# A change to a kernel

A Trainium2 kernel in raw Bass. Each change is traced through the code before it is run; then its result is given, and at the end why.

## The inputs

From the reference program:

~~~python
kernel_name = 'mk_xattn_seq_d1_seqx_r4_954da3'
~~~

The reference program's inputs, by name, type and shape:

~~~text
x: float32 [16, 112, 1024]
ctx_4096: float32 [16, 375, 1024]
L0_xattn_Wq: float32 [1024, 1024]
L0_xattn_Aq: float32 [1024, 16]
L0_xattn_Bq: float32 [16, 1024]
L0_xattn_Wk: float32 [1024, 256]
L0_xattn_Ak: float32 [1024, 16]
L0_xattn_Bk: float32 [16, 256]
L0_xattn_Wv: float32 [1024, 256]
L0_xattn_Av: float32 [1024, 16]
L0_xattn_Bv: float32 [16, 256]
L0_xattn_Wo: float32 [1024, 1024]
L0_xattn_Ao: float32 [1024, 16]
L0_xattn_Bo: float32 [16, 1024]
~~~

## The kernel

This version passes the check below. Parts that the changes do not touch are left out, as marked.

~~~python
from contextlib import ExitStack
import concourse.bass as bass
from concourse import mybir
ALU = mybir.AluOpType
ACT = mybir.ActivationFunctionType
AX = mybir.AxisListType
F32 = mybir.dt.float32
F32R = mybir.dt.float32r
B, NQ, H = 16, 112, 1024
NT = 375
NH, NKV, HD = 32, 8, 32
R = 16
LORA = 32.0 / 16.0
P = 128
KC = H // P
HALVES = 2
JH = NKV // HALVES
RH = NH // NKV
QH = RH * NQ
KVW = NKV * HD
TC = 3
TR = NT // TC
NTE = NT + 1
QG = 4
GROUPS = B // QG
QS = 4
CTX_ROWS = (slice(0, 112), slice(112, 125))
SM = 1.0 / float(HD) ** 0.5
ROWS = B * NQ
OT = ROWS // P
BANK = 512
WBLK = H
assert TR * TC == NT and QH <= BANK and OT * P == ROWS and GROUPS * QG == B
STK = 3 * HD
NS = TC * JH
SUMS = 2 * JH
NN = JH * RH
STM = STK + 1
NAT = 0
STB = 2
TURN = 3
VA, VB = 4, 5
CTX = 6
DEN = 7
S_IN_DEN = (1, 3, 5, 7, 9, 11)
FOLD = 2
DENSE = 4
OUT = (6, 4)
EARLY = [(0, 0, VA), (1, 0, VB), (0, 1, TURN), (1, 1, VA), (2, 0, VB), (2, 1, TURN)]
EARLY_TILES = 3
LAST_PIECE = [2, 3, 5]
O_TURN = (1, 2)
O_FOLDS = {(1, 4): 0, (1, 6): 1, (2, 0): 2, (2, 2): 3, (2, 4): 4, (2, 6): 5, (3, 0): 6, (3, 2): 7}
WO_KEEP = 7
LEFT_FROM = 4
PLAN = sorted(
    [("S", i, 0.01 + 0.065 * i) for i in range(TC * JH)]
    + [("A", 0, 0.005), ("D", 0, 0.005), ("P", 0, 0.815)]
    + [("I", 0, 0.35), ("J", 0, 0.45)]
    + [("N", i, 0.02 + 0.045 * i) for i in range(JH * RH)] + [("M", 0, 0.805)]
    + [(f"{kind}0", j, 0.53 + 0.045 * j) for kind in "EF" for j in range(JH)]
    + [(f"{kind}1", j, 0.82) for kind in "EF" for j in range(JH)],
    key=lambda item: item[2])
LATE_M = 0.825
COST = {"S": QH, "P": 16 * QH, "N": NTE, "M": 2 * NQ, "V": 3 * KVW, "T": 2 * NT, "K": 2.7 * NTE,
        "O": 3 * BANK}
LAG = 3
EXTRA = {"U": [("X", 0, 0.35), ("Y", 0, 0.5)], "O0": [("X", 1, 0.35), ("Y", 1, 0.4)],
         "O1": [("X", 2, 0.2), ("Y", 2, 0.6)], "O2": [("X", 3, 0.2), ("Y", 3, 0.45)]}
def half_order(h, has):
    dense = []
    if h == 0:
        for k in range(KC):
            dense += [("V", t, k) for t in range(TC) if "V" in has]
            dense += [("T", k - LAG, 0)] if "T" in has and k >= LAG else []
    if h == 1:
        for k in range(KC):
            dense += [("K", 0, k)] if "K" in has else []
            dense += [("T", KC - LAG + k // 2, 0)] if "T" in has and k % 2 == 0 and k // 2 < LAG else []
        dense += [("K", 1, k) for k in range(KC) if "K" in has]
    for n in range(HALVES + 1):
        if f"O{n}" in has:
            dense += [("O", p, k) for p in (2 * n, 2 * n + 1) for k in range(KC)]
    need = {"S": "A", "P": "A", "D": "D", "A": "D", "I": "G", "J": "G", "N": "N", "M": "N",
            "E0": "K", "F0": "K", "E1": "K", "F1": "K"}
    plan = [item for item in PLAN if need[item[0]] in has]
    if "K" in has:
        plan = [item if item[0] != "M" else ("M", 0, LATE_M) for item in plan]
    plan = sorted(plan + [item for name in EXTRA if name in has for item in EXTRA[name]], key=lambda item: item[2])
    order, at = [], 0
    total = sum(COST.get(piece[0], 0) for piece in dense + plan)
    for piece in dense:
        while plan and plan[0][2] * total <= at:
            order.append((plan[0][0], plan[0][1], 0))
            at += COST.get(plan.pop(0)[0], 0)
        order.append(piece)
        at += COST[piece[0]]
        if piece[0] == "K" and piece[2] == KC - 1:
            early = [item for item in order if item[0] in (f"E{piece[1]}", f"F{piece[1]}")]
            order = [item for item in order if item not in early] + early
    order += [(kind, i, 0) for kind, i, _ in plan]
    for half in range(HALVES if "K" in has else 0):
        assert order.index(("K", half, KC - 1)) < order.index((f"E{half}", 0, 0))
    return order + [("E", 0, 0)]
def score_bank(i):
    return DEN if i in S_IN_DEN else STB
def natural_banks(b, h):
    return (NAT, NAT + 1, VB) if h == 1 and b < B - 2 else (NAT, NAT + 1)
def at_least(eng, sem, n):
    if not isinstance(n, int) or n > 0:
        eng.wait_ge(sem, n)
def xattn_kernel(nc, x, ctxt, Wq, Aq, Bq, Wk, Ak, Bk, Wv, Av, Bv, Wo, Ao, Bo, out):
    stack = ExitStack()
    with stack:
        base = (nc.sbuf_base + 31) // 32 * 32
        limit = nc.sbuf_usable_end
        top = [base]
        def region(size):
            at = top[0]
            top[0] += (size + 31) // 32 * 32
            assert top[0] <= limit, (top[0], limit)
            return at
        def place(name, shape, dt, at):
            n = 4
            for s in shape[1:]:
                n *= s
            return nc.alloc_sbuf_tensor_at(name, shape, dt, offset=at), at + (n + 31) // 32 * 32
        r_small = region(512 + 128 + 128 + 2 * NQ * 4 + 512)
        r_ab = region(2 * 4 * H)
        r_w = region(2 * KC * H * 4)
        r_kv = region(4 * KC * KVW * 4)
        r_ct = region(2 * KC * QG * NQ * 4)
        r_cin = region(TC * H * 4)
        r_ks = region(2 * NKV * NTE * 4)
        r_v = region(2 * TC * KVW * 4)
        r_x = region(QG * H * 4 + 2 * QG * QH * 4)
        at = r_small
        ident, at = place("ident", [P, P], F32, at)
        ones, at = place("ones", [TR, HD], F32, at)
        maxima, at = place("maxima", [NQ, HALVES, JH * RH], F32, at)
        neg_max, at = place("neg_max", [JH * RH, HALVES, NQ], F32R, at)
        a_in, at = place("a_in", [P, KC, R], F32, at)
        a_dup, at = place("a_dup", [P, KC, 4, 32], F32, r_ab)
        b_in, at = place("b_in", [P, H], F32, at)
        wq_hi, at = place("wq_hi", [P, KC, H], F32R, r_w)
        wq_lo, at = place("wq_lo", [P, KC, H], F32R, at)
        at = r_w
        qst = [None, None]
        for par in range(2):
            qst[par], at = place(f"q_stack{par}", [P, NKV, QH], F32R, at)
        probs, at = place("probs", [TR, TC, JH, QH], F32, at)
        prob_sum, at = place("prob_sum", [TR, JH, QH], F32, at)
        den_sb, at = place("denominators", [P, QH], F32, at)
        den_rows, at = place("den_rows", [NH, NQ], F32, at)
        inv_rows, at = place("inv_rows", [NH, NQ], F32, at)
        attn = [None, None]
        for h in range(HALVES):
            attn[h], at = place(f"attn{h}", [P, RH, NQ], F32, at)
        assert at <= r_kv
        wk_hi, at = place("wk_hi", [P, KC, KVW], F32R, r_kv)
        wk_lo, at = place("wk_lo", [P, KC, KVW], F32R, at)
        wv_hi, at = place("wv_hi", [P, KC, KVW], F32R, at)
# ... lines 163 to 166 left out
        ct_lo, at = place("ct_lo", [P, KC, NTE], F32R, r_ct + KC * QG * NQ * 4)
        ctx_in, at = place("ctx_in", [TR, TC, H], F32, r_cin)
        wo1, at = [None, None], r_kv
        for hl in range(2):
# ... lines 171 to 179 left out
        assert at <= top[0]
        kst, v_sb = [None, None], [None, None]
        at = r_ks
        for par in range(2):
            kst[par], at = place(f"k_stack{par}", [P, NKV, NTE], F32R, at)
        at = r_v
        for par in range(2):
            v_sb[par], at = place(f"v{par}", [TR, TC, KVW], F32, at)
        x_in, at = place("x_in", [NQ, QG, H], F32, r_x)
        qev_hi, at = place("q_out_hi", [P, QG, RH, NQ], F32R, at)
        qev_lo, at = place("q_out_lo", [P, QG, RH, NQ], F32R, at)
        def staging(tag, at):
            raw = [None, None]
            wsum = [None, None]
            for par in range(2):
                raw[par], at = place(f"w_raw{tag}{par}", [P, WBLK], F32, at)
                wsum[par], at = place(f"w_sum{tag}{par}", [P, WBLK], F32, at)
            a_st, at = place(f"a_stack{tag}", [P, KC, P], F32R, at)
            b_st, at = place(f"b_stack{tag}", [P, H], F32R, at)
            return raw, wsum, a_st, b_st, at
        raw1, wsum1, ast1, bst1, at = staging("_qkv", r_ks)
        assert at <= r_x
# ... lines 202 to 216 left out
        ps = stack.enter_context(nc.psum_tensor("ps", [P, 8, BANK], F32))
        q_scr = nc.dram_tensor("q_scratch", [2, B, HALVES, P, QH], F32, kind="Internal").ap()
        wo_scr = nc.dram_tensor("wo_scratch", [2, KC, P, H], F32, kind="Internal").ap()
        at_scr = nc.dram_tensor("attn_scratch", [P, KC, ROWS], F32, kind="Internal").ap()
        den_scr = nc.dram_tensor("den_scratch", [NH, ROWS], F32, kind="Internal").ap()
        inv_scr = nc.dram_tensor("inv_scratch", [NH, ROWS], F32, kind="Internal").ap()
        def sem(name):
            return stack.enter_context(nc.semaphore(name))
# ... lines 225 to 254 left out
        k_hi_set = sem("k_hi_set")
        k_lo_set = sem("k_lo_set")
        k_in = [[sem(f"k_in{h}{par}") for par in range(2)] for h in range(HALVES)]
        v_done = sem("v_done")
        v_set = sem("v_set")
        q_in = [[sem(f"q_in{h}{par}") for par in range(2)] for h in range(HALVES)]
        nat_done = sem("nat_done")
# ... lines 262 to 277 left out
        wo_stored = [sem("wo_stored0"), sem("wo_stored1")]
        wo0_in = sem("wo_left_in")
        wo1_in = [sem(f"wo_right_in{n}") for n in range(KC // 2)]
        at_in = [sem("at_in0"), sem("at_in1")]
        res_in = [sem("res_in0"), sem("res_in1")]
        inv_in = [sem("inv_in0"), sem("inv_in1")]
        at_normal = sem("at_normal")
        at_hi_set = sem("at_hi_set")
        at_lo_set = sem("at_lo_set")
        o_done = sem("o_done")
        o_added = sem("o_added")
        out_stored = [sem("out_stored0"), sem("out_stored1")]
        block = stack.enter_context(nc.Block())
        x_rows = x.rearrange("b q n -> (b q) n")
        out_rows = out.rearrange("b q n -> (b q) n")
        def ct_bank(b, k):
            return NAT + k % 2 if isinstance(b, int) and b == 0 else TURN
        def q_bank(g, c):
            first = isinstance(g, int) and g == 0 and c in (2, 3)
            return CTX + c % 2 if first else DENSE + c % 2
        def natural(w):
            return w.rearrange("(k p) n -> k p n", p=P)
        W_ALL = [
            (Wq, Aq, Bq, H), (Wk, Ak, Bk, KVW), (Wv, Av, Bv, KVW), (Wo, Ao, Bo, H),
        ]
        W_O = 3
        FIRST_BLOCK = [0, KC, KC + 2, KC + 4, 2 * KC + 4]
        QKV_BLOCKS = FIRST_BLOCK[W_O]
        A_LOADS = [16, 32, 48, 48 + 16 * NKV]
        B_LOADS = [16 * 4 * (w + 1) for w in range(4)]
        RAW_LOADS = []
        for g in range(FIRST_BLOCK[4]):
            before = RAW_LOADS[g - 2] if g >= 2 else 0
            RAW_LOADS.append(before + 16 * (JH if g >= QKV_BLOCKS else 1))
        def lo_by_pool(g):
            return int(g % 2 == 1 and not KC <= g < QKV_BLOCKS)
        def lo_count(g):
            return sum(lo_by_pool(n) == lo_by_pool(g) for n in range(g + 1))
        def wait_lo(eng, g):
            eng.wait_ge(w_lo[lo_by_pool(g)], lo_count(g))
        def wait_qkv(eng):
            wait_lo(eng, QKV_BLOCKS - 1)
            wait_lo(eng, KC - 1)
        def w_block(w, n):
            if w == 0:
                return wq_hi[:, n, :], wq_lo[:, n, :]
            if w == W_O:
                return raw1[n % 2][:, :].bitcast(F32R), wsum1[n % 2][:, :].bitcast(F32R)
            hi, lo = (wk_hi, wk_lo) if w == 1 else (wv_hi, wv_lo)
            return (t[:, 4 * n:4 * n + 4, :].rearrange("p k n -> p (k n)") for t in (hi, lo))
        def run_steps(eng, step, second_queries):
            full = ({"A", "D", "V", "T", "N", "Q"}, {"A", "D", "G", "T", "K", "C", "N", "Q"})
            step(-1, 0, (set(), {"K"}))
            second_queries()
            step(-1, 1, ({"V", "T", "N"}, {"T", "K", "C", "N"}))
            step(0, 0, (full[0] - {"D"}, full[1] - {"G"}))
            for pair in range((B - 4) // 2):
                step(pair, 1, full)
                step(pair, 2, full)
            step(B // 2 - 2, 1, (full[0] | {"L"}, full[1] - {"C"}))
            step(B // 2 - 1, 0, ({"A", "D", "V", "N", "U"}, {"A", "D", "G", "N", "O0"}))
            step(B // 2 - 1, 1, ({"A", "D", "O1"}, {"A", "D", "G", "O2"}))
        def store_den(eng, n, b, h):
            eng.wait_ge(den_copied, n + 1)
            rows = den_scr.rearrange("(j h r) n -> h j r n", j=JH, h=HALVES)
            eng.dma_start(rows[h, :, :, bass.ds(b * NQ, NQ)],
                          den_sb[0:P:HD, :].rearrange("j (r q) -> j r q", r=RH)).then_inc(den_stored, 16)
        def load_den(eng, b):
            eng.dma_start(den_rows[:, :], den_scr[:, bass.ds(b * NQ, NQ)]).then_inc(den_in, 16)
        def store_inv(eng, b):
            eng.wait_ge(inv_set, b + 1)
            eng.dma_start(inv_scr[:, bass.ds(b * NQ, NQ)], inv_rows[:, :]).then_inc(inv_stored, 16)
        def added(t):
            return LAST_PIECE[t] + 1 if t < EARLY_TILES else 2 * t + 2
        def load_residual(eng, t):
            at_least(eng, out_stored[t % 2], 16 * (t // 2))
            eng.dma_start(res[t % 2][:, :], x_rows[t * P:(t + 1) * P, :]).then_inc(res_in[t % 2], 16)
        def store_tile(eng, t):
            eng.wait_ge(o_added, added(t))
            eng.dma_start(out_rows[t * P:(t + 1) * P, :], res[t % 2][:, :]).then_inc(out_stored[t % 2], 16)
        @block.sync
        def _(sp):
            def load_ab(w):
                W, A, Bm, width = W_ALL[w]
                if w:
                    sp.wait_ge(a_placed, w)
                if w == W_O:
                    heads = A.rearrange("(g r d) e -> g d r e", g=NKV, r=RH)
                    for g in range(NKV):
                        half, j = g // JH, g % JH
                        sp.dma_start(a_in[j * HD:(j + 1) * HD, half * RH:(half + 1) * RH, :], heads[g]
                                     ).then_inc(a_loaded, 16)
                else:
                    sp.dma_start(a_in[:, :, :], A.rearrange("(k p) r -> p k r", p=P)).then_inc(a_loaded, 16)
                if w:
                    sp.wait_ge(b_lo, w)
                else:
                    sp.wait_ge(zeroed, 1)
                for quad in range(4):
                    sp.dma_start(b_in[32 * quad:32 * quad + R, 0:width], Bm).then_inc(b_loaded, 16)
            def load_raw(w, n):
                W = W_ALL[w][0]
                g = FIRST_BLOCK[w] + n
                raw = raw1
                if w == W_O and n >= 2:
                    sp.wait_ge(wo_stored[n % 2], 32 * (n // 2))
                elif g >= 2:
                    sp.wait_ge(w_summed, g - 1)
                if w == W_O:
                    half, r = n // RH, n % RH
# ... lines 388 to 396 left out
            def load_x(g):
                for half in range(2):
                    load_x_half(g, half)
            def load_x_half(g, half):
                cols = slice(half * H // 2, (half + 1) * H // 2)
                sp.dma_start(x_in[:, :, cols], x[bass.ds(g * QG, QG), :, cols].rearrange("b q n -> q b n")
                             ).then_inc(x_loaded[half], 16)
            def load_ctx(b):
                tokens = ctxt[bass.ds(b, 1), :, :].rearrange("b (t p) n -> p (b t) n", p=TR)
                for rows in CTX_ROWS:
                    sp.dma_start(ctx_in[rows, :, :], tokens[rows, :, :]).then_inc(ctx_loaded, 16)
# ... lines 408 to 417 left out
            def store_q(g, n):
                half, r0 = n // 2, 2 * (n % 2)
                sp.wait_ge(q_lo_set, g * 2 * RH + 2 * (n + 1))
                for hl, t in ((0, qev_hi), (1, qev_lo)):
                    sp.dma_start(q_scr[hl, bass.ds(g * QG, QG), half, :, r0 * NQ:(r0 + 2) * NQ]
                                 .rearrange("b p n -> p b n"),
                                 t[:, :, r0:r0 + 2, :].bitcast(F32).rearrange("p b r q -> p b (r q)")
                                 ).then_inc(q_stored[n % 2], 16)
            def store_wo(n):
                wait_lo(sp, QKV_BLOCKS + n)
                for hl, t in enumerate((raw1, wsum1)):
                    sp.dma_start(wo_scr[hl, n, :, :], t[n % 2][:, :]).then_inc(wo_stored[n % 2], 16)
            def rows_q(g, n):
                if (g, 2 * n) in O_FOLDS:
                    block = O_FOLDS[g, 2 * n]
                    store_wo(block)
                    if block + 2 < KC:
                        load_raw(W_O, block + 2)
                store_q(g, n)
            def next_x(g):
                sp.wait_ge(xt_turned, (g + 1) * KC)
                load_x(g + 1)
# ... lines 440 to 458 left out
            def load_q(pair, off, h):
                b = 2 * pair + off
                for n, hl in enumerate((0, 1, 0)):
                    sp.dma_start(qst[off % 2][32 * n:32 * n + HD, h * JH:(h + 1) * JH, :].bitcast(F32),
                                 q_scr[hl, bass.ds(b, 1), h, :, :].rearrange("b (j d) n -> d (b j) n", d=HD)
                                 ).then_inc(q_in[h][off % 2], 16)
            def twin_k(b, half):
                sp.wait_ge(k_hi_set, NKV * b + (half + 1) * JH)
                heads = slice(half * JH, (half + 1) * JH)
                sp.dma_start(kst[b % 2][HD:2 * HD, heads, :].bitcast(F32), kst[b % 2][0:HD, heads, :].bitcast(F32)
                             ).then_inc(k_in[half][b % 2], 16)
# ... lines 470 to 475 left out
            def second_queries():
                sp.wait_ge(q_done, GROUPS * 2 * RH)
                load_q(0, 1, 0)
                load_q(0, 1, 1)
                for par in range(2):
                    sp.wait_ge(q_stored[par], GROUPS * QS // 2 * 32)
            def store_attn(b, h):
                sp.wait_ge(attn_set, 2 * b + h + 1)
                sp.dma_start(at_scr[:, h * RH:(h + 1) * RH, bass.ds(b * NQ, NQ)], attn[h][:, :, :]
                             ).then_inc(attn_stored[h], 16)
            def load_inv(t, par):
                for j in range(JH):
                    sp.dma_start(inv[par][j * HD:(j + 1) * HD, :, :],
                                 inv_scr[j * KC:(j + 1) * KC, bass.ds(t * P, P)].partition_broadcast(HD)
                                 ).then_inc(inv_in[par], 16)
            def load_attn(t):
                load_rows(t)
                load_inv(t, t % 2)
            def load_rows(t):
                last = min((t * P + P - 1) // NQ + 1, B)
                for h in range(HALVES):
                    sp.wait_ge(attn_stored[h], 16 * last)
                sp.wait_ge(inv_stored, 16 * last)
                at_least(sp, at_lo_set, t - 1)
                sp.dma_start(at_raw[t % 2][:, :, :], at_scr[:, :, t * P:(t + 1) * P]).then_inc(at_in[t % 2], 16)
            def load_left(k):
                for hl in range(2):
                    to = wo0[hl][:, k, :] if k < WO_KEEP else wo0_end[hl][:, :]
                    sp.dma_start(to.bitcast(F32), wo_scr[hl, k, :, 0:BANK]).then_inc(wo0_in, 16)
            def load_right(hl):
                for n in range(KC // 2):
                    sp.dma_start(wo1[hl][:, 2 * n:2 * n + 2, :].bitcast(F32),
                                 wo_scr[hl, 2 * n:2 * n + 2, :, BANK:H].rearrange("k p n -> p k n")
                                 ).then_inc(wo1_in[n], 16)
            def step(pair, off, has):
                b = 2 * pair + off
                for h in range(HALVES):
                    for kind, i, k in half_order(h, has[h]):
                        if kind == "A":
                            store_attn(b - 1 + h, 1 - h)
                        elif kind == "D":
                            if "G" in has[h]:
                                at_least(sp, den_stored, 16 * 2 * b)
                            store_den(sp, 2 * b + h - 1, b - 1 + h, 1 - h)
                            if "G" in has[h]:
                                load_den(sp, b - 1)
                        elif kind == "J":
                            store_inv(sp, b - 1)
                        elif kind == "F0" and i == JH - 1:
                            twin_k(b + 2, 0)
                            if "C" in has[h]:
                                sp.wait_ge(ct_turned, (b + 3) * KC)
                                load_ctx(b + 3)
                        elif kind == "F1" and i == JH - 1:
                            twin_k(b + 2, 1)
                        elif kind == "M":
                            sp.wait_ge(m_neg, 2 * (b + 1) + h + 1)
                            sp.dma_start(qst[(off + 1) % 2][STK:STM, h * JH:(h + 1) * JH, :].bitcast(F32)
                                         .rearrange("p j (r q) -> p (j r) q", r=RH),
                                         neg_max[:, h, :].bitcast(F32)).then_inc(m_in[h], 16)
                        elif kind == "S" and i == 5 and h == 0 and LEFT_FROM <= b < LEFT_FROM + KC:
                            load_left(b - LEFT_FROM)
                        elif kind == "S" and i == 5 and "L" in has[h]:
                            load_rows(0)
                            load_inv(0, 0)
                        elif kind == "S" and i == 0 and "U" in has[h]:
                            sp.wait_ge(ct_turned, B * KC)
                            load_rows(1)
                            sp.wait_ge(k_done, 2 * B)
                            load_right(0)
                        elif kind == "S" and i == 0 and "O0" in has[h]:
                            sp.wait_ge(v_done, 2 * B)
                            load_inv(1, 1)
                            load_residual(sp, 0)
                            load_right(1)
                            load_attn(2)
                        elif kind == "S" and i == NS - 1 and "O0" in has[h]:
                            sp.wait_ge(st_done, NS * 2 * (B - 1))
                            load_residual(sp, 1)
                        elif kind == "S" and i == 1 and "O1" in has[h]:
                            load_attn(3)
                        elif kind == "S" and i == 1 and "O2" in has[h]:
                            for t in range(2):
                                store_tile(sp, t)
                                load_residual(sp, t + 2)
                            load_attn(4)
                        elif kind == "E" and "Q" in has[h]:
                            sp.wait_ge(st_done, NS * (2 * b + h + 1))
                            load_q(pair, off + 2, h)
            run_steps(sp, step, second_queries)
            store_attn(B - 1, 1)
            store_den(sp, 2 * B - 1, B - 1, 1)
# ... lines 568 to 576 left out
        def _(pool):
            def pool_lo(w, n):
                g = FIRST_BLOCK[w] + n
                pool.wait_ge(w_hi, g + 1)
                hi, lo = w_block(w, n)
                pool.tensor_tensor(lo, wsum1[g % 2][:, :], hi, ALU.subtract
                                   ).then_inc(w_lo[1], 1)
# ... lines 584 to 599 left out
            for par, t in enumerate((ct_hi, ct_lo)):
                pool.memset(t[:, :, NT:NTE].bitcast(F32), 0.0).then_inc(ones_row, 1)
                pool.wait_ge(ones_row, par + 3)
            def step(pair, off, has):
                b = 2 * pair + off
                for h in range(HALVES):
                    n = 2 * b + h
                    for kind, i, k in half_order(h, has[h]):
                        if kind == "S" and JH <= i < 2 * JH:
                            j = i - JH
                            if j == 0:
                                at_least(pool, den_done, n)
                            pool.wait_ge(exp_done, NS * n + i + 1)
                            pool.tensor_tensor(prob_sum[:, j, :], probs[:, 0, j, :], probs[:, 1, j, :], ALU.add
                                               ).then_inc(psum_added, 1)
                        elif kind == "S" and i >= 2 * JH:
                            j = i - 2 * JH
                            pool.wait_ge(psum_added, SUMS * n + j + 1)
                            pool.wait_ge(exp_done, NS * n + i + 1)
                            pool.tensor_tensor(prob_sum[:, j, :], prob_sum[:, j, :], probs[:, 2, j, :], ALU.add
                                               ).then_inc(psum_added, 1)
            run_steps(pool, step, lambda: None)
        @block.tensor
        def _(pe):
            pe.wait_ge(ident_set, 3)
            def mm3(dst, l_hi, l_lo, r_hi, r_lo, start, stop):
                pe.matmul(dst, l_hi, r_hi, start=start, stop=False)
                pe.matmul(dst, l_hi, r_lo, start=False, stop=False)
                return pe.matmul(dst, l_lo, r_hi, start=False, stop=stop)
            def turn_a(w, bank):
                if w:
                    pe.wait_ge(w_summed, FIRST_BLOCK[w])
                pe.wait_ge(a_placed, w + 1)
                for k in range(KC):
                    mm = pe.transpose(ps[:, bank + k // 4, (k % 4) * P:(k % 4 + 1) * P],
                                      a_dup[:, k, :, :].rearrange("p a r -> p (a r)"), ident[:, :])
                mm.then_inc(a_turned, 1)
# ... lines 637 to 654 left out
            def turn_x(g, k):
                if k in (0, KC // 2):
                    pe.wait_ge(x_loaded[k // (KC // 2)], 16 * g + 16)
                at_least(pe, xt_lo_set, g * KC + k - 1)
                for b in range(QG):
                    mm = pe.transpose(ps[:, NAT + k % 2, b * NQ:(b + 1) * NQ], x_in[:, b, k * P:(k + 1) * P],
                                      ident[0:NQ, 0:NQ])
                mm.then_inc(xt_turned, 1)
            def q_piece(g, c, k):
                cols = slice(c * P, (c + 1) * P)
                return mm3(ps[:, q_bank(g, c), 0:QG * NQ], wq_hi[:, k, cols], wq_lo[:, k, cols],
                           xt_hi[:, k, :], xt_lo[:, k, :], k == 0, k == KC - 1)
            def q_chunk(g, c, after={}):
# ... lines 668 to 686 left out
            def turn_ctx(b, k):
# ... lines 688 to 690 left out
                if bank != TURN:
                    at_least(pe, ct_lo_set, k - 1)
                elif k == 0:
                    pe.wait_ge(k_lo_set, NKV * b)
                else:
                    pe.wait_ge(ct_lo_set, b * KC + k)
                for t in range(TC):
                    mm = pe.transpose(ps[:, bank, t * TR:(t + 1) * TR], ctx_in[:, t, k * P:(k + 1) * P],
                                      ident[0:TR, 0:TR])
                mm.then_inc(ct_turned, 1)
            def q_first(k):
                wait_lo(pe, k)
                pe.wait_ge(xt_lo_set, k + 1)
                for c in range(4):
                    mm = q_piece(0, c, k)
                    if k == KC - 1:
                        mm.then_inc(q_done, 1)
            turn_a(0, FOLD)
            for k in range(KC):
                turn_x(0, k)
                fold(0, k, FOLD)
                if k >= 2:
                    q_first(k - 2)
            q_first(KC - 2)
            q_first(KC - 1)
            turn_a(1, FOLD)
            q_chunk(0, 4)
            fold(1, 0, FOLD)
            q_chunk(0, 5, {4: lambda: fold(1, 1, FOLD)})
            q_chunk(0, 6, {4: lambda: turn_a(2, FOLD)})
            q_chunk(0, 7, {0: lambda: fold(2, 0, FOLD), 5: lambda: fold(2, 1, FOLD)})
            pe.wait_ge(q_lo_set, 2 * RH - 1)
            for g in range(1, GROUPS):
                for c in range(2 * RH):
                    if (g, c) == O_TURN:
                        q_chunk(g, c, {KC // 2: lambda: turn_a(W_O, FOLD)})
                    elif (g, c) in O_FOLDS:
                        q_chunk(g, c, {KC // 2: lambda n=O_FOLDS[g, c]: fold(W_O, n, FOLD)})
                    else:
                        q_chunk(g, c)
                if g < GROUPS - 1:
                    pe.wait_ge(q_lo_set, g * 2 * RH + 2 * RH - 1)
            pe.wait_ge(q_lo_set, GROUPS * 2 * RH - 1)
            wait_qkv(pe)
            pe.wait_ge(ones_row, 4)
            def step(pair, off, has):
                b = 2 * pair + off
                cur, nxt = off % 2, (off + 1) % 2
                for h in range(HALVES):
                    n = 2 * b + h
                    m = 2 * (b + 1) + h
                    for kind, i, k in half_order(h, has[h]):
                        if kind == "V":
                            if k == 0 and i == 0:
                                at_least(pe, k_lo_set, NKV * (b + 1) + JH)
                            dst = ps[0:TR, VA + i // 2, (i % 2) * KVW:(i % 2 + 1) * KVW]
                            rows = slice(i * TR, (i + 1) * TR)
                            pe.matmul(dst, ct_hi[:, k, rows], wv_hi[:, k, :], start=(k == 0 and i != 1), stop=False,
                                      skip_group_check=True)
                            pe.matmul(dst, ct_hi[:, k, rows], wv_lo[:, k, :], start=False, stop=False,
                                      skip_group_check=True)
                            mm = pe.matmul(dst, ct_lo[:, k, rows], wv_hi[:, k, :], start=False,
                                           stop=(k == KC - 1), skip_group_check=True)
                            if k == KC - 1 and i >= 1:
                                mm.then_inc(v_done, 1)
                        elif kind == "T":
                            turn_ctx(b + 2, i)
                        elif kind == "K":
                            if k == 0:
                                at_least(pe, v_set, 2 * (b + 1) + 2)
                                if i == 1:
                                    pe.wait_ge(ct_lo_set, (b + 3) * KC)
                            if i == 0:
                                pe.wait_ge(ct_lo_set, (b + 2) * KC + k + 1)
                            cols = slice(i * P, (i + 1) * P)
                            mm = mm3(ps[:, (VA, TURN)[i], 0:NTE], wk_hi[:, k, cols], wk_lo[:, k, cols],
                                     ct_hi[:, k, :], ct_lo[:, k, :], k == 0, k == KC - 1)
                            if k == KC - 1:
                                mm.then_inc(k_done, 1)
                        elif kind == "S":
                            if i == 0:
                                pe.wait_ge(m_in[h], 16 * (b + 1))
                            same = [s for s in range(i) if score_bank(s) == score_bank(i)]
                            if i == 0:
                                at_least(pe, exp_done, NS * n - 1)
                            elif i == S_IN_DEN[0]:
                                at_least(pe, den_copied, n)
                            else:
                                pe.wait_ge(exp_done, NS * n + same[-1] + 1)
                            g, c = h * JH + i % JH, i // JH
                            pe.matmul(ps[0:TR, score_bank(i), 0:QH], kst[cur][0:STM, g, c * TR:(c + 1) * TR],
                                      qst[cur][0:STM, g, :], start=True, stop=True).then_inc(st_done, 1)
                        elif kind == "N":
                            banks = natural_banks(b, h)
                            if i == 0:
                                pe.wait_ge(q_in[h][nxt], 48 * (pair + (off + 1) // 2 + 1))
                                pe.wait_ge(k_in[h][nxt], 16 * (pair + (off + 1) // 2 + 1))
                                pe.wait_ge(k_lo_set, JH * (m + 1))
                            if len(banks) == 3 and i == 2:
                                pe.wait_ge(v_set, 2 * (b + 1) + 2)
                            if i == 1 - h:
                                at_least(pe, m_neg, m)
                            if m > 0 or i >= len(banks):
                                at_least(pe, max_done, NN * m + i + 1 - len(banks))
                            g, rr = h * JH + i // RH, i % RH
                            mm = pe.matmul(ps[0:NQ, banks[i % len(banks)], 0:NTE], qst[nxt][0:STK, g, rr * NQ:(rr + 1) * NQ],
                                           kst[nxt][0:STK, g, :], start=True, stop=True)
                            mm.then_inc(nat_done, 1)
                        elif kind == "M":
                            pe.wait_ge(max_done, NN * (m + 1))
                            pe.transpose(ps[0:JH * RH, NAT + h, 0:NQ], maxima[:, h, :], ident[0:NQ, 0:NQ]
                                         ).then_inc(m_turned, 1)
                        elif kind == "P":
                            pe.wait_ge(exp_done, NS * (n + 1))
                            at_least(pe, attn_set, n)
                            pe.wait_ge(v_set, 2 * (b + 1))
                            for c in range(TC):
                                for j in range(JH):
                                    g = h * JH + j
                                    mm = pe.matmul(ps[HD * j:HD * (j + 1), CTX, 0:QH],
                                                   v_sb[cur][:, c, g * HD:(g + 1) * HD], probs[:, c, j, :],
                                                   start=(c == 0), stop=(c == TC - 1))
                                mm.then_inc(pv_done, 1)
                            denominators(n)
                        elif kind == "O":
                            t, side, bank = EARLY[i]
                            if k == 0:
                                pe.wait_ge(at_lo_set, t + 1)
                                if i < 2:
                                    pe.wait_ge(v_set, 2 * B)
                                    pe.wait_ge(wo0_in, 2 * KC * 16)
                                elif i == 2:
                                    pe.wait_ge(k_lo_set, NKV * B)
                                else:
                                    pe.wait_ge(o_added, i - 2)
# ... lines 826 to 830 left out
            def wo(hl, side, k):
                if side == 1:
                    return wo1[hl][:, k, :]
                return wo0[hl][:, k, :] if k < WO_KEEP else wo0_end[hl][:, :]
            def o_piece(par, side, k, bank):
                return mm3(ps[:, bank, :], at_hi[par][:, k, :], at_lo[par][:, k, :],
                           wo(0, side, k), wo(1, side, k), k == 0, k == KC - 1)
            def denominators(n):
                pe.wait_ge(psum_added, SUMS * (n + 1))
                for j in range(JH):
                    mm = pe.matmul(ps[HD * j:HD * (j + 1), DEN, 0:QH], ones[:, :], prob_sum[:, j, :],
                                   start=True, stop=True)
                mm.then_inc(den_done, 1)
            run_steps(pe, step, lambda: None)
            def tile(t):
                pe.wait_ge(at_lo_set, t + 1)
# ... lines 847 to 860 left out
        def _(act):
            def ab_hi(w, bank):
                a_st, b_st = ast1, bst1
                width = W_ALL[w][3]
                act.wait_ge(b_loaded, B_LOADS[w])
                at_least(act, folded, FIRST_BLOCK[w])
                act.activation(b_st[:, 0:width], b_in[:, 0:width], ACT.Copy).then_inc(b_hi, 1)
                act.wait_ge(a_turned, w + 1)
                act.activation(a_st[:, :, :].rearrange("p k n -> p (k n)"),
                               ps[:, bank:bank + 2, :].rearrange("p a n -> p (a n)"), ACT.Copy, scale=LORA
                               ).then_inc(a_hi, 1)
            def block_hi(w, n):
                g = FIRST_BLOCK[w] + n
                act.wait_ge(w_summed, g + 1)
                hi, lo = w_block(w, n)
                act.activation(hi, wsum1[g % 2][:, :], ACT.Copy).then_inc(w_hi, 1)
            def x_hi(g, k):
                act.wait_ge(xt_turned, g * KC + k + 1)
                act.activation(xt_hi[:, k, :], ps[:, NAT + k % 2, 0:QG * NQ], ACT.Copy).then_inc(xt_hi_set, 1)
            def q_hi(g, c):
                if c % 2 == 0:
                    at_least(act, q_stored[c // 2 % 2], 32 * (QS // 2 * g + c // 4))
                act.wait_ge(q_done, g * 2 * RH + c + 1)
                act.activation(qev_hi[:, :, c % RH, :],
                               ps[:, q_bank(g, c), 0:QG * NQ].rearrange("p (b q) -> p b q", b=QG), ACT.Copy
                               ).then_inc(q_hi_set, 1)
            def ctx_hi(b, k):
                act.wait_ge(ct_turned, b * KC + k + 1)
                act.activation(ct_hi[:, k, 0:NT], ps[:, ct_bank(b, k), 0:NT], ACT.Copy).then_inc(ct_hi_set, 1)
            def k_hi(b, half, j):
                act.wait_ge(k_done, 2 * b + half + 1)
                at_least(act, st_done, NS * (2 * (b - 2) + half + 1))
                act.activation(kst[b % 2][0:HD, half * JH + j, :], ps[HD * j:HD * (j + 1), (VA, TURN)[half], 0:NTE],
                               ACT.Copy).then_inc(k_hi_set, 1)
            ab_hi(0, FOLD)
            for k in range(KC):
                x_hi(0, k)
                block_hi(0, k)
            q_hi(0, 0)
            q_hi(0, 1)
            ab_hi(1, FOLD)
            for c in range(2, 5):
                q_hi(0, c)
            block_hi(1, 0)
            block_hi(1, 1)
            q_hi(0, 5)
            ab_hi(2, FOLD)
            q_hi(0, 6)
            for k in range(KC):
                x_hi(1, k)
                if k in (0, 5):
                    block_hi(2, k // 5)
            q_hi(0, 7)
            for g in range(1, GROUPS):
                for c in range(2 * RH - 1):
                    if (g, c) == O_TURN:
                        ab_hi(W_O, FOLD)
                    if (g, c) in O_FOLDS:
                        block_hi(W_O, O_FOLDS[g, c])
                    q_hi(g, c)
                if g < GROUPS - 1:
                    for k in range(KC):
                        x_hi(g + 1, k)
                    q_hi(g, 2 * RH - 1)
            for k in range(KC):
                ctx_hi(0, k)
            q_hi(GROUPS - 1, 2 * RH - 1)
            def step(pair, off, has):
                b = 2 * pair + off
                cur, nxt = off % 2, (off + 1) % 2
                for h in range(HALVES):
                    n = 2 * b + h
                    m = 2 * (b + 1) + h
                    for kind, i, k in half_order(h, has[h]):
                        if kind == "V" and k == KC - 1 and i >= 1:
                            act.wait_ge(v_done, 2 * (b + 1) + i)
                            wide = 2 * KVW if i == 1 else KVW
                            c0 = 0 if i == 1 else 2
                            act.activation(v_sb[nxt][:, c0:i + 1, :].rearrange("p c n -> p (c n)"),
                                           ps[0:TR, VA + i // 2, 0:wide], ACT.Copy).then_inc(v_set, 1)
                        elif kind == "T":
                            ctx_hi(b + 2, i)
                        elif kind in ("E0", "E1"):
                            k_hi(b + 2, int(kind == "E1"), i)
                        elif kind == "S":
                            c, j = i // JH, i % JH
                            act.wait_ge(st_done, NS * n + i + 1)
                            at_least(act, pv_done, 3 * n + c - 2)
                            at_least(act, psum_added, SUMS * (n - 1) + j + 1 + (JH if c == 2 else 0))
                            act.activation(probs[:, c, j, :], ps[0:TR, score_bank(i), 0:QH], ACT.Exp, scale=SM
                                           ).then_inc(exp_done, 1)
                        elif kind == "D":
                            copy_den(n - 1)
                        elif kind == "M":
                            act.wait_ge(m_turned, m + 1)
                            at_least(act, m_in[h], 16 * (b + 1))
                            act.activation(neg_max[:, h, :], ps[0:JH * RH, NAT + h, 0:NQ], ACT.Copy, scale=-1.0
                                           ).then_inc(m_neg, 1)
                        elif kind == "Y":
                            split(i)
            def copy_den(n):
                act.wait_ge(den_done, n + 1)
                at_least(act, den_stored, 16 * n)
                act.activation(den_sb[:, :], ps[:, DEN, 0:QH], ACT.Copy).then_inc(den_copied, 1)
            def split(t):
                act.wait_ge(at_normal, t + 1)
                if t >= 2:
                    act.wait_ge(o_done, added(t - 2))
                if t == 1:
                    act.wait_ge(v_done, 2 * B)
                act.activation(at_hi[t % 2][:, :, :], at_raw[t % 2][:, :, :], ACT.Copy).then_inc(at_hi_set, 1)
            run_steps(act, step, lambda: None)
            copy_den(2 * B - 1)
            for t in range(EARLY_TILES + 1, OT):
                split(t)
                store_tile(act, t - 2)
                load_residual(act, t)
            for t in range(OT - 2, OT):
                store_tile(act, t)
            for par in range(2):
                act.wait_ge(out_stored[par], 16 * (OT // 2))
        @block.vector
        def _(dve):
            dve.memset(a_dup[:, :, :, :].rearrange("p k a r -> p (k a r)"), 0.0).then_inc(a_placed_pad, 1)
            dve.wait_ge(a_placed_pad, 1)
            def ab_place(w):
                dve.wait_ge(a_loaded, A_LOADS[w])
                at_least(dve, a_turned, w)
                for quad in range(4):
                    op = dve.tensor_copy(a_dup[:, :, quad, 0:R], a_in[:, :, :])
                op.then_inc(a_placed, 1)
            def ab_lo(w, bank):
                a_st, b_st = ast1, bst1
# ... lines 994 to 1024 left out
            def block_lo(w, n):
                g = FIRST_BLOCK[w] + n
                if lo_by_pool(g):
                    return
                dve.wait_ge(w_hi, g + 1)
                hi, lo = w_block(w, n)
                dve.tensor_tensor(lo, wsum1[g % 2][:, :], hi, ALU.subtract
                                  ).then_inc(w_lo[0], 1)
            def x_lo(g, k):
                dve.wait_ge(xt_hi_set, g * KC + k + 1)
                dve.tensor_tensor(xt_lo[:, k, :], ps[:, NAT + k % 2, 0:QG * NQ], xt_hi[:, k, :], ALU.subtract
                                  ).then_inc(xt_lo_set, 1)
            def q_lo(g, c):
                dve.wait_ge(q_hi_set, g * 2 * RH + c + 1)
                dve.tensor_tensor(qev_lo[:, :, c % RH, :],
                                  ps[:, q_bank(g, c), 0:QG * NQ].rearrange("p (b q) -> p b q", b=QG),
                                  qev_hi[:, :, c % RH, :], ALU.subtract).then_inc(q_lo_set, 1)
            def ctx_lo(b, k):
                dve.wait_ge(ct_hi_set, b * KC + k + 1)
                dve.tensor_tensor(ct_lo[:, k, 0:NT], ps[:, ct_bank(b, k), 0:NT], ct_hi[:, k, 0:NT], ALU.subtract
                                  ).then_inc(ct_lo_set, 1)
            def k_lo(b, half, j):
                dve.wait_ge(k_hi_set, NKV * b + half * JH + j + 1)
                dve.tensor_tensor(kst[b % 2][2 * HD:3 * HD, half * JH + j, :],
                                  ps[HD * j:HD * (j + 1), (VA, TURN)[half], 0:NTE],
                                  kst[b % 2][0:HD, half * JH + j, :], ALU.subtract).then_inc(k_lo_set, 1)
            ab_place(0)
            ab_lo(0, FOLD)
# ... lines 1053 to 1095 left out
            def invert(b):
                dve.wait_ge(den_in, 16 * (b + 1))
                at_least(dve, inv_stored, 16 * b)
                dve.reciprocal(inv_rows[:, :], den_rows[:, :]).then_inc(inv_set, 1)
            def copy_attn(b, n, h):
                dve.wait_ge(pv_done, TC * (n + 1))
                at_least(dve, attn_stored[h], 16 * b)
                dve.tensor_copy(attn[h][:, :, :].rearrange("p r q -> p (r q)"), ps[:, CTX, 0:QH]
                                ).then_inc(attn_set, 1)
            def step(pair, off, has):
                b = 2 * pair + off
                cur = off % 2
                for h in range(HALVES):
                    n = 2 * b + h
                    m = 2 * (b + 1) + h
                    for kind, i, k in half_order(h, has[h]):
                        if kind == "T":
                            ctx_lo(b + 2, i)
                        elif kind in ("F0", "F1"):
                            k_lo(b + 2, int(kind == "F1"), i)
                        elif kind == "N":
                            dve.wait_ge(nat_done, NN * m + i + 1)
                            banks = natural_banks(b, h)
                            dve.tensor_reduce(maxima[:, h, i:i + 1], ps[0:NQ, banks[i % len(banks)], 0:NT], AX.X,
                                              ALU.max).then_inc(max_done, 1)
                        elif kind == "I":
                            invert(b - 1)
                        elif kind == "A":
                            copy_attn(b - 1 + h, n - 1, 1 - h)
                        elif kind == "X":
                            normalise(i)
                        elif kind == "Y":
                            split(i)
                        elif kind == "S" and i == 2 and "O1" in has[h]:
                            add_residual(1)
                        elif kind == "O" and k == KC - 1 and i != 1:
                            add_residual(i)
            def normalise(t):
                dve.wait_ge(at_in[t % 2], 16 * (t // 2 + 1))
                dve.wait_ge(inv_in[t % 2], 16 * JH * (t // 2 + 1))
                dve.tensor_tensor(at_raw[t % 2][:, :, :], at_raw[t % 2][:, :, :], inv[t % 2][:, :, :], ALU.mult
                                  ).then_inc(at_normal, 1)
            def split(t):
                dve.wait_ge(at_hi_set, t + 1)
                dve.tensor_tensor(at_lo[t % 2][:, :, :], at_raw[t % 2][:, :, :], at_hi[t % 2][:, :, :], ALU.subtract
                                  ).then_inc(at_lo_set, 1)
            def add_residual(piece):
                if piece < len(EARLY):
                    t, m, bank = EARLY[piece]
                else:
                    t, m = piece // 2, piece % 2
                    bank = OUT[t % 2] + m
                dve.wait_ge(res_in[t % 2], 16 * (t // 2 + 1))
                dve.wait_ge(o_done, piece + 1)
                part = res[t % 2][:, m * BANK:(m + 1) * BANK]
                dve.tensor_tensor(part, ps[:, bank, :], part, ALU.add).then_inc(o_added, 1)
            run_steps(dve, step, lambda: None)
            copy_attn(B - 1, 2 * B - 1, 1)
            normalise(EARLY_TILES + 1)
# ... lines 1155 to 1164 left out
_INS = ['x', 'ctx_4096', 'L0_xattn_Wq', 'L0_xattn_Aq', 'L0_xattn_Bq', 'L0_xattn_Wk', 'L0_xattn_Ak', 'L0_xattn_Bk',
        'L0_xattn_Wv', 'L0_xattn_Av', 'L0_xattn_Bv', 'L0_xattn_Wo', 'L0_xattn_Ao', 'L0_xattn_Bo']
_OUTS = [((B, NQ, H), 'float32')]
def kernel(**inputs):
# ... lines 1169 to 1174 left out
    for name in _INS:
        a = _np.ascontiguousarray(inputs[name])
        arrays[f"in_{name}_dram"] = a
        args.append(nc.dram_tensor(f"in_{name}_dram", a.shape, _mybir.dt.from_np(a.dtype), kind="ExternalInput").ap())
    for i, (shape, dtype) in enumerate(_OUTS):
        dt = _mybir.dt.from_np(_np.dtype(dtype))
        args.append(nc.dram_tensor(f"out_{i}_dram", shape, dt, kind="ExternalOutput").ap())
    xattn_kernel(nc, *args)
    r = _run(nc, [arrays], core_ids=[0])
    return r.results[0]["out_0_dram"]
~~~

## The check

Each version is built for the chip and then run in the instruction-level simulator with its race detector on. The run must end, and the outputs must be finite and agree with the reference within bounds. A version can fail by a data race, a semaphore race, a deadlock, NaN or inf, wrong values, a read of memory that it has not written, or a refusal by the build. The simulator fills memory that was never written with NaN and refuses most reads of bytes that still belong to an earlier tile.

## Change 1, to the kernel above

~~~diff
--- before.py
+++ after.py
@@ -62,6 +62,8 @@
     + [(f"{kind}1", j, 0.82) for kind in "EF" for j in range(JH)],
     key=lambda item: item[2])
 LATE_M = 0.825
+FIRST_N = (0.2, 0.02)
+FIRST_KEYS = {"E0": 0.3, "F0": 0.3, "E1": 0.52, "F1": 0.52}
 COST = {"S": QH, "P": 16 * QH, "N": NTE, "M": 2 * NQ, "V": 3 * KVW, "T": 2 * NT, "K": 2.7 * NTE,
         "O": 3 * BANK}
 LAG = 3
@@ -78,14 +80,21 @@
             dense += [("K", 0, k)] if "K" in has else []
             dense += [("T", KC - LAG + k // 2, 0)] if "T" in has and k % 2 == 0 and k // 2 < LAG else []
         dense += [("K", 1, k) for k in range(KC) if "K" in has]
+        dense += [("V", t, k) for k in range(KC) for t in range(TC) if "V2" in has]
     for n in range(HALVES + 1):
         if f"O{n}" in has:
             dense += [("O", p, k) for p in (2 * n, 2 * n + 1) for k in range(KC)]
     need = {"S": "A", "P": "A", "D": "D", "A": "D", "I": "G", "J": "G", "N": "N", "M": "N",
             "E0": "K", "F0": "K", "E1": "K", "F1": "K"}
     plan = [item for item in PLAN if need[item[0]] in has]
-    if "K" in has:
+    if "K" in has and "A" in has:
         plan = [item if item[0] != "M" else ("M", 0, LATE_M) for item in plan]
+    if "N" in has and "A" not in has:
+        plan = [item if item[0] != "N" else ("N", item[1], FIRST_N[h] + 0.045 * item[1]) for item in plan]
+        plan = [item if item[0] != "M" else ("M", 0, 0.98) for item in plan]
+    if "V2" in has:
+        plan = [item if item[0] not in FIRST_KEYS else (item[0], item[1], FIRST_KEYS[item[0]] + 0.03 * item[1])
+                for item in plan]
     plan = sorted(plan + [item for name in EXTRA if name in has for item in EXTRA[name]], key=lambda item: item[2])
     order, at = [], 0
     total = sum(COST.get(piece[0], 0) for piece in dense + plan)
@@ -105,7 +114,7 @@
 def score_bank(i):
     return DEN if i in S_IN_DEN else STB
 def natural_banks(b, h):
-    return (NAT, NAT + 1, VB) if h == 1 and b < B - 2 else (NAT, NAT + 1)
+    return (NAT, NAT + 1, VB) if h == 1 and 0 <= b < B - 2 else (NAT, NAT + 1)
 def at_least(eng, sem, n):
     if not isinstance(n, int) or n > 0:
         eng.wait_ge(sem, n)
@@ -329,8 +338,8 @@
             full = ({"A", "D", "V", "T", "N", "Q"}, {"A", "D", "G", "T", "K", "C", "N", "Q"})
             step(-1, 0, (set(), {"K"}))
             second_queries()
-            step(-1, 1, ({"V", "T", "N"}, {"T", "K", "C", "N"}))
-            step(0, 0, (full[0] - {"D"}, full[1] - {"G"}))
+            step(-1, 1, ({"V", "T", "N"}, {"T", "K", "C", "N", "V2"}))
+            step(0, 0, (full[0] - {"D", "V"}, full[1] - {"G"}))
             for pair in range((B - 4) // 2):
                 step(pair, 1, full)
                 step(pair, 2, full)
@@ -742,7 +751,8 @@
                     for kind, i, k in half_order(h, has[h]):
                         if kind == "V":
                             if k == 0 and i == 0:
-                                at_least(pe, k_lo_set, NKV * (b + 1) + JH)
+                                at_least(pe, k_lo_set, NKV * (b + 1 + h) + JH)
+                                at_least(pe, v_set, 2 * (b + 1 + h))
                             dst = ps[0:TR, VA + i // 2, (i % 2) * KVW:(i % 2 + 1) * KVW]
                             rows = slice(i * TR, (i + 1) * TR)
                             pe.matmul(dst, ct_hi[:, k, rows], wv_hi[:, k, :], start=(k == 0 and i != 1), stop=False,
@@ -933,10 +943,10 @@
                     m = 2 * (b + 1) + h
                     for kind, i, k in half_order(h, has[h]):
                         if kind == "V" and k == KC - 1 and i >= 1:
-                            act.wait_ge(v_done, 2 * (b + 1) + i)
+                            act.wait_ge(v_done, 2 * (b + 1 + h) + i)
                             wide = 2 * KVW if i == 1 else KVW
                             c0 = 0 if i == 1 else 2
-                            act.activation(v_sb[nxt][:, c0:i + 1, :].rearrange("p c n -> p (c n)"),
+                            act.activation(v_sb[(b + 1 + h) % 2][:, c0:i + 1, :].rearrange("p c n -> p (c n)"),
                                            ps[0:TR, VA + i // 2, 0:wide], ACT.Copy).then_inc(v_set, 1)
                         elif kind == "T":
                             ctx_hi(b + 2, i)
~~~

### Trace

1. The hunks, in order.
- `FIRST_N` and `FIRST_KEYS`: new constants for plan positions.
- `half_order`: "V2" appends the 24 V pieces after K in half 1. `LATE_M` now needs "A". N/M move where "N" is present without "A". E/F move where "V2" is present.
- `natural_banks`: b = -1 now gets two banks (0, 1), without VB (5).
- `run_steps`: batch 1's V moves from step(0,0) h=0 to step(-1,1) h=1.
- PE V: the `k_lo_set` threshold gains h, and a `v_set` wait is new. It touches banks 4 and 5.
- ACT V: the `v_done` threshold gains h, and the destination becomes `v_sb[(b + 1 + h) % 2]`.

2. Which calls change? step(-1,0) has {"K"} only: no N, M or V2, so its plan is unchanged. step(-1,1) is the only call with "N" and without "A". In step(0,0) h=0 the set is {"A","T","N","Q"}. `need["A"]` is "D", so no copy_attn or store_attn with a negative index appears there.

3. Does `half_order` keep its assertion? For step(-1,1) h=1: K 16*1015.2 = 16243, T 3*750 = 2250, V 24*768 = 18432, N 16*376 = 6016, M 224, total about 43165. K0 ends near 12600 to 13000 and E0 starts at 0.3*43165 = 12950. K1 ends near 22600 and E1 starts at 22446. Pieces placed too soon are lifted by `order = [...] + early` to just behind the last K piece, so `order.index(("K", half, KC - 1))` stays below E. F0 3 falls at 0.39 (16834), before the first V2 piece. F1 3 falls at 0.61, before the half ends.

4. V2 on PE, b=-1, h=1. Bank 4 held K half 0 of batch 1. The wait is `k_lo_set >= 8*1+4 = 12`: batch 0 gives 8, F0 of batch 1 gives 4 more. Each k_lo waits for its `k_hi_set`, so the ACT reads of bank 4 are done as well. Banks 4 and 5 also held V of batch 0; `v_set >= 2*(−1+1+1) = 2` is both ACT copies of it. For h=0 at b=-1 the values are 4 and 0, as before; at b=1 they are 20 and 4. All are reachable, and both sources precede in the common order.

5. PSUM flags: `start=(k == 0 and i != 1)`. Tile 0 clears bank 4's bits over the quadrants of 125 partitions, and tile 1 overwrites its clear columns 256:512. The Trainium skill's PSUM page says first_mm clears the bank's bits rather than its data, and a later write without it overwrites. Tile 2 starts bank 5. No second start comes before k = 7, so the sums stand.

6. Operands of V2: ct_hi/ct_lo of batch 1. T 0..4 come in h=0, T 5..7 beside K0. K1 waits `ct_lo_set >= (b + 3) * KC` = 16 ahead of V2, which covers all chunks. Are they overwritten too early? ACT's ctx_hi(2, 0) waits `ct_turned >= 17`, whose transpose comes after V2 on PE. The TensorE page says matmuls complete in program order, so the reads are over. The wv tiles were waited for by `wait_qkv(pe)`.

7. ACT V copy: h=0 waits v_done 1 and 2. h=1 waits 2*1+1 = 3 and 4, writing `v_sb[(−1+1+1)%2]` = v_sb[1]. For h=0, (b+1)%2 equals nxt. Step(0,0) issues no V; step(0,1) at b=1 waits 5 and 6 and writes v_sb[0], with P of b=0 earlier on PE. P at b=0 wants v_set 2, at b=1 wants 4. Does v_sb[1] overlay the weight staging? Staging from r_ks is 4*4096 + 4096 + 4096 = 24576 bytes. r_v starts at 24064 and v_sb[1] at 27136. No overlap.

8. N at b=-1. In h=0, m=0, banks 0 and 1 last held ctx 0 turns, released by K's `ct_lo_set` waits up to 8. In h=1, m=1: i=0 waits m_neg ≥ 1 (the ACT read of bank 0 after M) and max_done ≥ 15; i=1 waits 16. DVE calls the same `natural_banks`, so reader and writer agree. M in h=1 writes bank 1 after max_done 32. Step(0,0) h=0 i=1 waits m_neg ≥ 2 before bank 1, and i=0 waits max_done ≥ 31, already met by M's 32. No DVE read remains on VB while V2 writes it.

9. Does M at 0.98 starve anything? S at b=0 waits `m_in[h] >= 16`. Sync issues M of h=0 before entering h=1, after `m_neg` 1; ACT and DVE reach it in the same order. In h=1 M comes after the F1 pieces on sync, and those need only K1. Sync's F0 3 waits ct_turned 16, T 7, placed beside K0; then load_ctx(2) goes out.

10. Step(0,0) h=0 has only five T pieces as dense work. turn_ctx(2,0) waits `k_lo_set >= 16`, the F1 pieces of the previous half. T k waits ct_lo_set 16+k, served by T k-1. S (last 0.725), N (0.695), M (0.805) and P (0.815) keep their order. In h=1, K waits v_set ≥ 4 before bank 4, and N i=2 waits v_set ≥ 4 before VB: both supplied by V2.

11. kst[1] overlaps raw1/wsum1, which store_wo reads by DMA. The wait on the last `wo_stored` lies in omitted lines. The E0 write still waits k_done 3, with PE still behind the h=0 N pieces and their q_in wait, so the change removes no wait on that path.

12. No fault is met. The riskiest new access is V2's write of banks 4 and 5 in step(-1,1) h=1. It is closed by `at_least(pe, k_lo_set, NKV * (b + 1 + h) + JH)` with the `v_set` wait, and by `natural_banks` dropping VB for b < 0. Forecast: the version passes, with the remaining doubt in omitted lines.

Verdict before the run: it passes the check (chance of passing: 91 in 100).

### Result

The version passed the check. It also gave the right result on a Trainium2 chip.

## Why change 1 passed

A near version deadlocked:

~~~text
DeadlockException: Deadlock detected!
simulate(): machine quiescent with 33 timeline(s) still parked — deadlock:
  core 0 I-11885: parked on SemWait { wait: SyncWait { sync_type: semaphore, id: 146, ant_name: Some("nat_done"), wait_mode: sem_ge_imm, wait_value: Some(29), wait_reg: None }, receive_overhead_ns: 7 }
  core 0 I-3091: parked on SemWait { wait: SyncWait { sync_type: semaphore, id: 135, ant_name: Some("k_lo_set"), wait_mode: sem_ge_imm, wait_value: Some(12), wait_reg: None }, receive_overhead_ns: 12 }
[cut]
~~~

From that version to this one:

~~~diff
--- before.py
+++ after.py
@@ -64,4 +64,5 @@
 LATE_M = 0.825
 FIRST_N = (0.2, 0.02)
+FIRST_KEYS = {"E0": 0.3, "F0": 0.3, "E1": 0.52, "F1": 0.52}
 COST = {"S": QH, "P": 16 * QH, "N": NTE, "M": 2 * NQ, "V": 3 * KVW, "T": 2 * NT, "K": 2.7 * NTE,
         "O": 3 * BANK}
@@ -92,4 +93,7 @@
         plan = [item if item[0] != "N" else ("N", item[1], FIRST_N[h] + 0.045 * item[1]) for item in plan]
         plan = [item if item[0] != "M" else ("M", 0, 0.98) for item in plan]
+    if "V2" in has:
+        plan = [item if item[0] not in FIRST_KEYS else (item[0], item[1], FIRST_KEYS[item[0]] + 0.03 * item[1])
+                for item in plan]
     plan = sorted(plan + [item for name in EXTRA if name in has for item in EXTRA[name]], key=lambda item: item[2])
     order, at = [], 0
~~~

The easiest place to break is the first V piece of batch 1 in `step(-1,1)`, h=1. PE waits there for `k_lo_set` 8*1+4 = 12, so DVE must be able to issue all four F0 pieces before PE issues that V.

With `FIRST_KEYS`, F0 stands at 0.30 to 0.39 of about 43165, at most 16834. K1 ends near 22629, N 11 follows, and V begins near 23005, so the wait is met.

The near version lacks those lines, so F0 keeps 0.53, 0.575, 0.62 and 0.665. By hand count F0 0 (22877) just precedes the first V, N 12 (0.56) follows it, and F0 1 comes after N 12. `k_lo_set` would stand at 8+1 = 9.

The message fits: `nat_done` 29 is 16*1+12+1, DVE at N 12, and `k_lo_set` 12 is PE at V. The engines are likely, since the message names only semaphores. PE cannot issue N 12 before V, and DVE cannot reach F0 1 before N 12. The rule comes from the code: each engine walks one `half_order` in order, so a wait is never met if an increment it needs stands behind a piece for which the incrementing engine needs the waiting engine's later work.

The other risks close as well: `v_set` 2 for the banks, `v_sb[(b + 1 + h) % 2]` for the destination, and two banks for N at b = -1.

The trace in hindsight. The forecast was right. Steps 3 and 4 decided it: F0 3 at 16834 lies before the first V2 piece, and the `k_lo_set` 12 wait has its sources earlier in the common order. They do not show how narrow this is: with the old 0.53 positions only one F0 piece precedes V. Recounted: total 43165, K0 end 12628, K1 end 22629, staging 24576 bytes, `v_sb[1]` at 27136, `max_done` 15, 16 and 32. Step 11 rests partly on left-out lines about `wo_stored`. The pass settles that doubt for the simulator, and the right result on the chip agrees.

To carry over. When work with a new wait is appended to an order that every engine walks, count how many increments of the awaited semaphore stand before it in that order. Look for an awaiting engine's later piece that the incrementing engine must consume first.
